# A change to a kernel

A Trainium2 kernel in raw Bass. Each change is traced through the code before it is run; then its result is given, and at the end why.

## The inputs

The reference program's inputs, by name, type and shape:

~~~text
dense_ctx: float32 [2048, 16]
ids: int32 [2048, 27]
tbl_0: float32 [1250, 128]
tbl_1: float32 [1250, 128]
tbl_2: float32 [125000, 128]
tbl_3: float32 [1250, 128]
tbl_4: float32 [1000, 128]
tbl_5: float32 [1000, 128]
tbl_6: float32 [12500, 128]
tbl_7: float32 [1250, 128]
tbl_8: float32 [1000, 128]
tbl_9: float32 [12500, 128]
tbl_10: float32 [1000, 128]
tbl_11: float32 [1000, 128]
tbl_12: float32 [12500, 128]
tbl_13: float32 [1250, 128]
tbl_14: float32 [1250, 128]
tbl_15: float32 [1250, 128]
tbl_16: float32 [12500, 128]
tbl_17: float32 [1000, 128]
tbl_18: float32 [12500, 128]
tbl_19: float32 [12500, 128]
tbl_20: float32 [1000, 128]
tbl_21: float32 [12500, 128]
tbl_22: float32 [1250, 128]
tbl_23: float32 [1000, 128]
tbl_24: float32 [1000, 128]
tbl_25: float32 [1000, 128]
tbl_26: float32 [12500, 128]
W_top1: float32 [367, 512]
b_top1: float32 [512]
W_top2: float32 [512, 256]
b_top2: float32 [256]
W_top3: float32 [256, 1]
~~~

## The kernel

This version passes the check below.

~~~python
import concourse.bass as bass
from concourse import mybir
from contextlib import ExitStack
import numpy as np
P = 128
FEATURES = 27
DIM = 128
DENSE = 16
HALVES = 2
MACRO = HALVES * P
N_ONE_HOT = 9
def feature_order(table_rows):
    smallest = sorted(range(len(table_rows)), key=lambda f: (table_rows[f], f))[:N_ONE_HOT]
    one_hot = sorted(smallest)
    return [f for f in range(len(table_rows)) if f not in one_hot], one_hot
def pair_rows(order):
    rows = []
    for j in range(1, len(order)):
        for i in range(j):
            lo, hi = min(order[i], order[j]), max(order[i], order[j])
            rows.append(hi * (hi - 1) // 2 + lo)
    return rows
def build(nc, dense, ids, ids_t, tables, w1, b1, w2, b2, w3, out):
    f32, f32r, i32 = mybir.dt.float32, mybir.dt.float32r, mybir.dt.int32
    ALU, ACT = mybir.AluOpType, mybir.ActivationFunctionType
    batch = ids.shape[0]
    MACROS = batch // MACRO
    gathered, one_hot = feature_order([t.shape[0] for t in tables])
    NG, NO = len(gathered), len(one_hot)
    CHUNKS = 8
    ROWS_P = tables[one_hot[0]].shape[0] // CHUNKS
    HID1, HID2 = w2.shape
    NI = FEATURES - 1
    BLOCK = 32
    NJ = FEATURES - 1
    QUADS = P // 4
    BANK = 512
    BANKS = 2
    QB = QUADS // BANKS
    PAIRS = FEATURES * NJ // 2
    K1 = PAIRS + DENSE + 1
    KC = -(-K1 // P)
    K_LAST = K1 - (KC - 1) * P
    N1, N2 = HID1 // P, HID2 // P
    XP, OHR = 4, 8
    TB = -(-NG // 4)
    UPM = 2 * TB + NO
    GROUPS = [(k, min(2, NO - k)) for k in range(0, NO, 2)]
    STEPS = [(k, n, c) for k, n in GROUPS for c in range(CHUNKS)]
    OPM = len(STEPS)
    HEAD = OHR
    EARLY = GROUPS[len(GROUPS) // 2][0]
    EARLY = GROUPS[len(GROUPS) // 2][0]
    ACT_PACKS = 19
    STAGES = 4
    EARLY_ROWS = 4 * (TB - 1)
    UNITS = MACROS + 1
    assert OPM % OHR == 0 and QB * NJ <= BANK and QUADS == BLOCK
    ctx = ExitStack()
    with ctx:
        def sb(name, shape, dt=f32):
            return ctx.enter_context(nc.sbuf_tensor(name, shape, dt))
        def sem(name):
            return ctx.enter_context(nc.semaphore(name))
        ident = sb("ident", [P, P])
        first_row = sb("first_row", [P, 1])
        table_hi = [sb(f"table_hi{k}", [P, CHUNKS, DIM], f32r) for k in range(NO)]
        table_lo = [sb(f"table_lo{k}", [P, CHUNKS, DIM], f32r) for k in range(NO)]
        index = [sb(f"index{h}", [P, FEATURES], i32) for h in range(HALVES)]
        rows = [sb(f"rows{h}", [P, NG * DIM]) for h in range(HALVES)]
        id_rows = sb("id_rows", [P, NO, MACRO], i32)
        id_steps = sb("id_steps", [P, NO, MACRO])
        hot = [sb(f"hot{s}", [P, 2, MACRO], f32r) for s in range(OHR)]
        waiting = sb("waiting", [P, NO, P])
        emb = [sb(f"emb{h}", [P, QUADS, 4, FEATURES]) for h in range(HALVES)]
        byj = sb("byj", [P, HALVES, NJ, BLOCK])
        free = [emb[1][:, :, :, :].rearrange("p q s f -> p (q s f)")[:, i * CHUNKS * DIM:(i + 1) * CHUNKS * DIM]
                for i in range(STAGES - 1)]
        free += [byj[:, :, :, :].rearrange("p h j i -> p (h j i)")[:, 0:CHUNKS * DIM]]
        stage = [f.rearrange("p (c d) -> p c d", c=CHUNKS) for f in free]
        feats = sb("feats", [P, HALVES, K1])
        feats_t = sb("feats_t", [P, KC, MACRO])
        w1_sb = sb("w1_sb", [P, KC, HID1])
        w2_sb = sb("w2_sb", [P, N1, HID2])
        b2_sb = sb("b2_sb", [P, N2])
        w3_sb = sb("w3_sb", [P, N2])
        h1 = sb("h1", [P, N1, MACRO])
        h2 = sb("h2", [P, N2, MACRO])
        y_row = sb("y_row", [1, MACRO])
        look = [ctx.enter_context(nc.psum_tensor(f"look{i}", [P, BANK], f32)) for i in range(XP)]
        prod = ctx.enter_context(nc.psum_tensor("prod", [P, BANKS, BANK], f32))
        mlp = [ctx.enter_context(nc.psum_tensor(f"mlp{i}", [P, BANK], f32)) for i in range(2)]
        zeroed = sem("zeroed")
        consts_made = sem("consts_made")
        pads_set = sem("pads_set")
        weights_in = sem("weights_in")
        stage_in = [sem(f"stage_in{s}") for s in range(STAGES)]
        hi_made = sem("hi_made")
        lo_made = sem("lo_made")
        index_in = [sem(f"index_in{h}") for h in range(HALVES)]
        gather_open = sem("gather_open")
        rows_in = [sem(f"rows_in{h}") for h in range(HALVES)]
        last_rows_in = [sem(f"last_rows_in{h}") for h in range(HALVES)]
        ids_in = sem("ids_in")
        steps_made = sem("steps_made")
        hot_made = sem("hot_made")
        hot_used = sem("hot_used")
        turned_rows = sem("turned_rows")
        look_read = sem("look_read")
        joined = sem("joined")
        prod_full = sem("prod_full")
        blocks_turned = sem("blocks_turned")
        pairs_packed = sem("pairs_packed")
        last_packed = sem("last_packed")
        dense_in = sem("dense_in")
        turned_full = sem("turned_full")
        turned_read = sem("turned_read")
        l1_full, l1_read = sem("l1_full"), sem("l1_read")
        l2_full, l2_read = sem("l2_full"), sem("l2_read")
        l3_full, l3_read = sem("l3_full"), sem("l3_read")
        y_out = sem("y_out")
        N_WEIGHTS = KC + 4
        block = ctx.enter_context(nc.Block())
        def is_first(m):
            return isinstance(m, int) and m == 0
        def uses(m):
            return NO + m * UPM
        def rows_at(m, h):
            return 0 if h == 0 else TB if is_last(m) else TB + EARLY
        def table_at(k):
            return TB + k if k < EARLY else 2 * TB + k
        def use_before(m, v):
            if v >= XP:
                return uses(m) + (v - XP + 1)
            if is_first(m):
                return max(k for k in range(NO) if k % XP == v % XP) + 1
            return uses(m - 1) + (max(x for x in range(UPM) if x % XP == v % XP) + 1)
        def is_last(m):
            return isinstance(m, int) and m == MACROS - 1
        def over_macros(engine, body):
            body(0)
            body(1)
            with engine.Fori(2, MACROS - 1) as m:
                body(m)
            body(MACROS - 1)
        @block.sync
        def _(sp):
            def load_index(m, h):
                if not is_first(m):
                    sp.wait_ge(turned_rows, (m - 1) * (2 * TB) + (h + 1) * TB)
                sp.dma_start(index[h][:, :], ids[bass.ds(m * MACRO + h * P, P), :]).then_inc(index_in[h], 16)
            def load_ids(m):
                if not is_first(m):
                    sp.wait_ge(steps_made, m)
                src = ids_t[bass.ds(m, 1), :, :]
                sp.dma_start(id_rows[0:ROWS_P, :, :], src.broadcast_to([ROWS_P, NO, MACRO])).then_inc(ids_in, 16)
            def load_stage(k):
                if k >= STAGES:
                    sp.wait_ge(lo_made, k - STAGES + 1)
                sp.dma_start(stage[k % STAGES][0:ROWS_P, :, :],
                             tables[one_hot[k]].rearrange("(p c) d -> p c d", c=CHUNKS)
                             ).then_inc(stage_in[k % STAGES], 16)
            def load_weights():
                for c in range(KC):
                    n = P if c < KC - 1 else K_LAST - 1
                    sp.dma_start(w1_sb[0:n, c, :], w1[c * P:c * P + n, :]).then_inc(weights_in, 16)
                sp.dma_start(w1_sb[K_LAST - 1:K_LAST, KC - 1, :], b1).then_inc(weights_in, 16)
                sp.dma_start(w2_sb[:, :, :], w2.rearrange("(c p) n -> p c n", p=P)).then_inc(weights_in, 16)
                sp.dma_start(b2_sb[:, :], b2).then_inc(weights_in, 16)
                sp.dma_start(w3_sb[:, :], w3).then_inc(weights_in, 16)
            def store_y(u, start, n):
                sp.wait_ge(l3_read, u)
                sp.dma_start(out[bass.ds(start, n), :].rearrange("b o -> o b"),
                             y_row[0:1, 0:n]).then_inc(y_out, 16)
            def macro(m, ids=True):
                if ids:
                    load_ids(m + 2)
                load_index(m + 1, 0)
                if not isinstance(m, int) or m >= 2:
                    store_y(m - 1, (m - 2) * MACRO, MACRO)
                load_index(m + 1, 1)
            load_index(0, 0)
            load_stage(0)
            load_ids(0)
            load_stage(1)
            load_index(0, 1)
            for k in range(2, NO):
                load_stage(k)
            load_ids(1)
            load_weights()
            macro(0)
            macro(1)
            with sp.Fori(2, MACROS - 2) as m:
                macro(m)
            macro(MACROS - 2, ids=False)
            store_y(MACROS - 2, (MACROS - 3) * MACRO, MACRO)
            store_y(MACROS - 1, (MACROS - 2) * MACRO, MACRO)
            for h in range(HALVES):
                store_y(MACROS + h, (MACROS - 1) * MACRO + h * P, P)
            sp.wait_ge(y_out, 16 * UNITS)
        @block.gpsimd
        def _(pool):
            nc.gpsimd.memset(ident[:, :], 0.0).then_inc(zeroed, 1)
            nc.gpsimd.iota(first_row[:, :], pattern=[[0, 1]], base=0, channel_multiplier=CHUNKS,
                           allow_small_or_imprecise_dtypes=True).then_inc(consts_made, 1)
            pool.wait_ge(zeroed, 1)
            nc.gpsimd.affine_select(out=ident[:, :], in_=ident[:, :], compare_op=ALU.not_equal, fill=1.0,
                                    base=0, pattern=[[-1, P]], channel_multiplier=1).then_inc(consts_made, 1)
            def gather_macro(m):
                for h in range(HALVES):
                    pool.wait_ge(index_in[h], m * 16 + 16)
                    if not is_first(m):
                        pool.wait_ge(turned_rows, (m - 1) * (2 * TB) + (h + 1) * TB)
                    pool.sem_inc(gather_open, 1)
                    for g, f in enumerate(gathered):
                        nc.gpsimd.indirect_dma_start(
                            out=rows[h][:, g * DIM:(g + 1) * DIM], out_offset=None, in_=tables[f],
                            in_offset=bass.IndirectOffsetOnAxis(ap=index[h][:, f:f + 1], axis=0),
                        ).then_inc(rows_in[h] if g < EARLY_ROWS else last_rows_in[h], 16)
            over_macros(pool, gather_macro)
        @block.tensor
        def _(pe):
            pe.wait_ge(consts_made, 2)
            pe.wait_ge(pads_set, 2)
            def open_look(m, v):
                pe.wait_ge(look_read, use_before(m, v))
                return look[v % XP]
            def turn_rows(m, h):
                pe.wait_ge(rows_in[h], (m + 1) * (16 * EARLY_ROWS))
                for t in range(TB):
                    if t == TB - 1:
                        pe.wait_ge(last_rows_in[h], (m + 1) * (16 * (NG - EARLY_ROWS)))
                    bank = open_look(m, rows_at(m, h) + t)
                    for g in range(min(4, NG - 4 * t)):
                        at = (4 * t + g) * DIM
                        last = nc.tensor.transpose(bank[:, g * P:(g + 1) * P], rows[h][:, at:at + DIM], ident[:, :])
                    last.then_inc(turned_rows, 1)
            def look_up(m, open_bank, first_table, last_table):
                for x, (k, n, c) in enumerate(STEPS):
                    if not first_table <= k < last_table:
                        continue
                    if c == 0:
                        bank = [open_bank(k + i) for i in range(n)]
                        if is_first(m):
                            pe.wait_ge(lo_made, k + n)
                    pe.wait_ge(hot_made, m * OPM + (x + 1))
                    for i in range(n):
                        seen = hot[x % OHR][0:ROWS_P, i, :]
                        nc.tensor.matmul(bank[i][:, 0:MACRO], table_hi[k + i][0:ROWS_P, c, :], seen,
                                         start=(c == 0), stop=False)
                        last = nc.tensor.matmul(bank[i][:, 0:MACRO], table_lo[k + i][0:ROWS_P, c, :], seen,
                                                start=False, stop=(c == CHUNKS - 1))
                    last.then_inc(hot_used, 1)
            def first_bank_of(k):
                if k >= XP:
                    pe.wait_ge(look_read, k - XP + 1)
                return look[k % XP]
            def products(m, h):
                if not (is_first(m) and h == 0):
                    pe.wait_ge(blocks_turned, m * 2 + h)
                for q in range(QUADS):
                    bank = prod[:, q // QB, 0:NJ * QB].rearrange("p (j q) -> p j q", q=QB)
                    for s in range(4):
                        last = nc.tensor.matmul(bank[BLOCK * s:BLOCK * s + NI, :, q % QB],
                                                emb[h][:, q, s, 0:NI], emb[h][:, q, s, 1:FEATURES],
                                                start=True, stop=True, tile_position=(0, BLOCK * s))
                last.then_inc(prod_full, 1)
            def turn_feats(u, halves, dense_tiles, first=False):
                pe.wait_ge(pairs_packed, u)
                pe.wait_ge(dense_in, dense_tiles * 16)
                for c in range(KC):
                    if c == 2 and not first:
                        pe.wait_ge(l3_read, u - 1)
                    n = min(P, K1 - c * P)
                    for h in halves:
                        at = (c % 2) * MACRO + h * P
                        last = nc.tensor.transpose(mlp[c // 2][0:n, at:at + P], feats[:, h, c * P:c * P + n], ident[:, :])
                    if c % 2 == 1 or c == KC - 1:
                        last.then_inc(turned_full, 1)
            def layer1(u, lo, hi):
                pe.wait_ge(turned_read, u * 2)
                for n in range(N1):
                    for c in range(KC):
                        k = P if c < KC - 1 else K_LAST
                        last = nc.tensor.matmul(mlp[n // 2][:, (n % 2) * MACRO + lo:(n % 2) * MACRO + hi],
                                                w1_sb[0:k, c, n * P:(n + 1) * P], feats_t[0:k, c, lo:hi],
                                                start=(c == 0), stop=(c == KC - 1))
                    if n % 2 == 1:
                        last.then_inc(l1_full, 1)
            def layer2(u, lo, hi):
                pe.wait_ge(l1_read, u * 2)
                for n in range(N2):
                    for c in range(N1):
                        last = nc.tensor.matmul(mlp[0][:, n * MACRO + lo:n * MACRO + hi],
                                                w2_sb[:, c, n * P:(n + 1) * P], h1[:, c, lo:hi],
                                                start=(c == 0), stop=(c == N1 - 1))
                last.then_inc(l2_full, 1)
            def layer3(u, lo, hi):
                pe.wait_ge(l2_read, u)
                for c in range(N2):
                    last = nc.tensor.matmul(mlp[1][0:1, lo:hi], w3_sb[:, c:c + 1], h2[:, c, lo:hi],
                                            start=(c == 0), stop=(c == N2 - 1))
                last.then_inc(l3_full, 1)
            def last_half(h):
                u, lo, hi = MACROS + h, h * P, (h + 1) * P
                if h == HALVES - 1:
                    pe.wait_ge(last_packed, 1)
                turn_feats(u, [h], MACROS)
                layer1(u, lo, hi)
                layer2(u, lo, hi)
                layer3(u, lo, hi)
            def macro(m):
                first, last = is_first(m), is_last(m)
                turn_rows(m, 0)
                if not isinstance(m, int) or m >= 2:
                    layer3(m - 1, 0, MACRO)
                pe.wait_ge(look_read, uses(m) + TB)
                products(m, 0)
                if not first:
                    turn_feats(m, range(HALVES), m, isinstance(m, int) and m == 1)
                if not last:
                    look_up(m + 1, lambda k: open_look(m, table_at(k)), 0, EARLY)
                if not first:
                    if isinstance(m, int):
                        pe.wait_ge(weights_in, 16 * N_WEIGHTS)
                    layer1(m, 0, MACRO)
                if not last:
                    turn_rows(m, 1)
                    look_up(m + 1, lambda k: open_look(m, table_at(k)), EARLY, NO)
                if not first:
                    layer2(m, 0, MACRO)
                if last:
                    layer3(m, 0, MACRO)
                    last_half(0)
                    turn_rows(m, 1)
                pe.wait_ge(look_read, uses(m) + (rows_at(m, 1) + TB))
                pe.wait_ge(joined, m + 1)
                products(m, 1)
            look_up(0, first_bank_of, 0, NO)
            over_macros(pe, macro)
            last_half(1)
        def pack(copy, halves, j):
            at = j * (j - 1) // 2
            return copy(feats[:, halves[0]:halves[1], at:at + j], byj[:, halves[0]:halves[1], j - 1, 0:j])
        @block.scalar
        def _(act):
            def load_dense(m):
                if not is_first(m):
                    act.wait_ge(turned_full, m * 2)
                act.dma_start(feats[:, :, PAIRS:PAIRS + DENSE],
                              dense[bass.ds(m * MACRO, MACRO), :].rearrange("(h p) e -> p h e", p=P)
                              ).then_inc(dense_in, 16)
            def round_tables(k, n):
                for t in range(k, k + n):
                    act.wait_ge(stage_in[t % STAGES], 16 * (t // STAGES + 1))
                    nc.scalar.copy(table_hi[t][0:ROWS_P, :, :], stage[t % STAGES][0:ROWS_P, :, :]).then_inc(hi_made, 1)
            def copy_turned(m, h):
                for t in range(TB):
                    n = min(4, NG - 4 * t)
                    act.wait_ge(turned_rows, m * (2 * TB) + (h * TB + t + 1))
                    nc.scalar.copy(emb[h][:, :, :, 4 * t:4 * t + n].rearrange("p q s f -> p f s q"),
                                   look[(rows_at(m, h) + t) % XP][:, 0:n * P].rearrange("p (f s q) -> p f s q", s=4, q=QUADS)
                                   ).then_inc(look_read, 1)
            def copy_looked_up(m, bank_of, first_table, last_table):
                if first_table == 0 and not is_first(m):
                    act.wait_ge(joined, m)
                for g, (k, n) in enumerate(GROUPS):
                    if not first_table <= k < last_table:
                        continue
                    if is_first(m) and g + 1 < len(GROUPS):
                        round_tables(*GROUPS[g + 1])
                    act.wait_ge(hot_used, m * OPM + (g + 1) * CHUNKS)
                    for i in range(k, k + n):
                        bank = look[bank_of(i) % XP]
                        nc.scalar.copy(emb[0][:, :, :, NG + i].rearrange("p q s -> p s q"),
                                       bank[:, 0:P].rearrange("p (s q) -> p s q", s=4))
                        nc.scalar.copy(waiting[:, i, :], bank[:, P:MACRO]).then_inc(look_read, 1)
            def relu1(u, lo, hi):
                for i in range(2):
                    act.wait_ge(l1_full, u * 2 + (i - 1))
                    nc.scalar.activation(h1[:, 2 * i:2 * i + 2, lo:hi],
                                         mlp[i][:, :].rearrange("p (n b) -> p n b", n=2)[:, :, lo:hi],
                                         ACT.Relu).then_inc(l1_read, 1)
            def relu2(u, lo, hi):
                act.wait_ge(l2_full, u)
                for n in range(N2):
                    done = nc.scalar.activation(h2[:, n, lo:hi], mlp[0][:, n * MACRO + lo:n * MACRO + hi], ACT.Relu,
                                                bias=b2_sb[:, n:n + 1])
                done.then_inc(l2_read, 1)
            def macro(m):
                first, last = is_first(m), is_last(m)
                copy_turned(m, 0)
                if not first:
                    load_dense(m)
                if not last:
                    copy_looked_up(m + 1, table_at, 0, EARLY)
                if not first:
                    relu1(m, 0, MACRO)
                if not last:
                    copy_turned(m, 1)
                    copy_looked_up(m + 1, table_at, EARLY, NO)
                if not first:
                    if isinstance(m, int):
                        act.wait_ge(weights_in, 16 * N_WEIGHTS)
                    relu2(m, 0, MACRO)
                if last:
                    relu1(MACROS, 0, P)
                    relu2(MACROS, 0, P)
                    copy_turned(m, 1)
            load_dense(0)
            round_tables(*GROUPS[0])
            copy_looked_up(0, lambda k: k, 0, NO)
            over_macros(act, macro)
            act.wait_ge(blocks_turned, MACROS * 2)
            for j in range(ACT_PACKS, NJ + 1):
                done = pack(nc.scalar.copy, (1, 2), j)
            done.then_inc(last_packed, 1)
            relu1(UNITS, P, MACRO)
            relu2(UNITS, P, MACRO)
        @block.vector
        def _(dve):
            nc.vector.memset(prod[:, :, :], 0.0).then_inc(pads_set, 1)
            nc.vector.memset(feats[:, :, K1 - 1:K1], 1.0).then_inc(pads_set, 1)
            dve.wait_ge(consts_made, 2)
            def make_steps(m):
                dve.wait_ge(ids_in, m * 16 + 16)
                if not is_first(m):
                    dve.wait_ge(hot_made, m * OPM)
                nc.vector.tensor_scalar(id_steps[0:ROWS_P, :, :], id_rows[0:ROWS_P, :, :],
                                        first_row[0:ROWS_P, 0:1], None, ALU.subtract).then_inc(steps_made, 1)
                dve.wait_ge(steps_made, m + 1)
            def make_rest(k, n):
                for t in range(k, k + n):
                    dve.wait_ge(hi_made, t + 1)
                    nc.vector.tensor_tensor(table_lo[t][0:ROWS_P, :, :], stage[t % STAGES][0:ROWS_P, :, :],
                                            table_hi[t][0:ROWS_P, :, :].bitcast(f32),
                                            ALU.subtract).then_inc(lo_made, 1)
            def make_hot(m, first_step, last_step):
                for x in range(first_step, last_step):
                    k, n, c = STEPS[x]
                    if is_first(m) and c == 0:
                        make_rest(k, n)
                    if not (is_first(m) and x < OHR):
                        dve.wait_ge(hot_used, m * OPM + (x - OHR + 1))
                    nc.vector.tensor_scalar(hot[x % OHR][0:ROWS_P, 0:n, :], id_steps[0:ROWS_P, k:k + n, :],
                                            float(c), None, ALU.is_equal).then_inc(hot_made, 1)
            def copy_feats_t(u, lo, hi):
                dve.wait_ge(turned_full, u * 2 - 1)
                nc.vector.tensor_copy(feats_t[:, 0:2, lo:hi],
                                      mlp[0][:, :].rearrange("p (c b) -> p c b", c=2)[:, :, lo:hi]).then_inc(turned_read, 1)
                dve.wait_ge(turned_full, u * 2)
                nc.vector.tensor_copy(feats_t[0:K_LAST, 2, lo:hi], mlp[1][0:K_LAST, lo:hi]).then_inc(turned_read, 1)
            def turn_blocks(m, h):
                dve.wait_ge(prod_full, m * 2 + (h + 1))
                if h == 0 and not is_first(m):
                    dve.wait_ge(pairs_packed, m)
                nc.vector.transpose(byj[:, h, :, :],
                                    prod[:, :, 0:NJ * QB].rearrange("p b (j q) -> p j b q", q=QB)
                                    ).then_inc(blocks_turned, 1)
            def pack_pairs(tiles, halves, end):
                dve.wait_ge(blocks_turned, tiles)
                for j in range(1, end):
                    done = pack(nc.vector.tensor_copy, halves, j)
                done.then_inc(pairs_packed, 1)
            def join_waiting(m):
                dve.wait_ge(look_read, uses(m))
                if not is_first(m):
                    dve.wait_ge(prod_full, m * 2)
                nc.vector.tensor_copy(emb[1][:, :, :, NG:FEATURES].rearrange("p q s f -> p f s q"),
                                      waiting[:, :, :].rearrange("p f (s q) -> p f s q", s=4)).then_inc(joined, 1)
            def copy_y(u, lo, hi, first=False):
                if not first:
                    dve.wait_ge(y_out, u * 16 - 16)
                dve.wait_ge(l3_full, u)
                nc.vector.tensor_copy(y_row[0:1, 0:hi - lo], mlp[1][0:1, lo:hi]).then_inc(l3_read, 1)
            def macro(m, steps=True):
                if not is_first(m):
                    turn_blocks(m - 1, 1)
                    pack_pairs(m * 2, (0, 2), NJ + 1)
                if not isinstance(m, int) or m >= 2:
                    copy_y(m - 1, 0, MACRO, isinstance(m, int) and m == 2)
                join_waiting(m)
                turn_blocks(m, 0)
                if not is_first(m):
                    copy_feats_t(m, 0, MACRO)
                if not is_last(m):
                    make_hot(m + 1, HEAD, OPM)
                if steps:
                    make_steps(m + 2)
                    make_hot(m + 2, 0, HEAD)
            make_steps(0)
            make_hot(0, 0, OPM)
            make_steps(1)
            make_hot(1, 0, HEAD)
            for m in range(3):
                macro(m)
            with dve.Fori(3, MACROS - 2) as m:
                macro(m)
            macro(MACROS - 2, steps=False)
            macro(MACROS - 1, steps=False)
            pack_pairs(MACROS * 2 - 1, (0, 1), NJ + 1)
            copy_y(MACROS - 1, 0, MACRO)
            copy_feats_t(MACROS, 0, P)
            copy_y(MACROS, 0, P)
            turn_blocks(MACROS - 1, 1)
            pack_pairs(MACROS * 2, (1, 2), ACT_PACKS)
            copy_feats_t(UNITS, P, MACRO)
            copy_y(UNITS, P, MACRO)
def kernel(**inputs):
    import concourse.bacc as bacc
    from concourse.bass_utils import run_bass_kernel_spmd
    nc = bacc.Bacc("TRN2", target_bir_lowering=False, num_devices=1)
    arrays = {}
    def give(name, array):
        array = np.ascontiguousarray(array)
        arrays[f"in_{name}"] = array
        return nc.dram_tensor(f"in_{name}", array.shape, mybir.dt.from_np(array.dtype), kind="ExternalInput").ap()
    tables = [np.asarray(inputs[f"tbl_{f}"]) for f in range(FEATURES)]
    gathered, one_hot = feature_order([t.shape[0] for t in tables])
    w1 = np.asarray(inputs["W_top1"])
    pairs = FEATURES * (FEATURES - 1) // 2
    rows = pair_rows(gathered + one_hot) + list(range(pairs, w1.shape[0]))
    ids = np.asarray(inputs["ids"])
    out = nc.dram_tensor("out_0", (ids.shape[0], 1), mybir.dt.float32, kind="ExternalOutput").ap()
    build(nc, give("dense", inputs["dense_ctx"]), give("ids", ids), give("ids_t", ids[:, one_hot].reshape(-1, MACRO, len(one_hot)).transpose(0, 2, 1)),
          [give(f"tbl_{f}", t) for f, t in enumerate(tables)],
          give("w1", w1[rows]), give("b1", np.asarray(inputs["b_top1"]).reshape(1, -1)),
          give("w2", inputs["W_top2"]), give("b2", np.asarray(inputs["b_top2"]).reshape(-1, P).T),
          give("w3", np.asarray(inputs["W_top3"]).reshape(-1, P).T), out)
    return run_bass_kernel_spmd(nc, [arrays], core_ids=[0]).results[0]["out_0"]
~~~

## The check

Each version is built for the chip and then run in the instruction-level simulator with its race detector on. The run must end, and the outputs must be finite and agree with the reference within bounds. A version can fail by a data race, a semaphore race, a deadlock, NaN or inf, wrong values, a read of memory that it has not written, or a refusal by the build. The simulator fills memory that was never written with NaN and refuses most reads of bytes that still belong to an earlier tile.

## Change 1, to the kernel above

~~~diff
--- before.py
+++ after.py
@@ -45,7 +45,7 @@
     XP, OHR = 4, 8
     TB = -(-NG // 4)
     UPM = 2 * TB + NO
-    GROUPS = [(k, min(2, NO - k)) for k in range(0, NO, 2)]
+    GROUPS = ([(0, 1)] if NO % 2 else []) + [(k, 2) for k in range(NO % 2, NO, 2)]
     STEPS = [(k, n, c) for k, n in GROUPS for c in range(CHUNKS)]
     OPM = len(STEPS)
     HEAD = OHR
@@ -54,7 +54,7 @@
     ACT_PACKS = 19
     STAGES = 4
     EARLY_ROWS = 4 * (TB - 1)
-    UNITS = MACROS + 1
+    N_IDS = 2
     assert OPM % OHR == 0 and QB * NJ <= BANK and QUADS == BLOCK
     ctx = ExitStack()
     with ctx:
@@ -90,6 +90,7 @@
         look = [ctx.enter_context(nc.psum_tensor(f"look{i}", [P, BANK], f32)) for i in range(XP)]
         prod = ctx.enter_context(nc.psum_tensor("prod", [P, BANKS, BANK], f32))
         mlp = [ctx.enter_context(nc.psum_tensor(f"mlp{i}", [P, BANK], f32)) for i in range(2)]
+        half_banks = [[mlp[1], mlp[0]], [look[0], look[1]]]
         zeroed = sem("zeroed")
         consts_made = sem("consts_made")
         pads_set = sem("pads_set")
@@ -101,6 +102,7 @@
         gather_open = sem("gather_open")
         rows_in = [sem(f"rows_in{h}") for h in range(HALVES)]
         last_rows_in = [sem(f"last_rows_in{h}") for h in range(HALVES)]
+        first_ids_in = sem("first_ids_in")
         ids_in = sem("ids_in")
         steps_made = sem("steps_made")
         hot_made = sem("hot_made")
@@ -137,23 +139,25 @@
             return uses(m - 1) + (max(x for x in range(UPM) if x % XP == v % XP) + 1)
         def is_last(m):
             return isinstance(m, int) and m == MACROS - 1
-        def over_macros(engine, body):
+        def over_macros(engine, body, last_body=None):
             body(0)
             body(1)
             with engine.Fori(2, MACROS - 1) as m:
                 body(m)
-            body(MACROS - 1)
+            (last_body or body)(MACROS - 1)
         @block.sync
         def _(sp):
             def load_index(m, h):
                 if not is_first(m):
                     sp.wait_ge(turned_rows, (m - 1) * (2 * TB) + (h + 1) * TB)
                 sp.dma_start(index[h][:, :], ids[bass.ds(m * MACRO + h * P, P), :]).then_inc(index_in[h], 16)
+            def load_first_ids(first, last, arrived):
+                sp.dma_start(id_rows[0:ROWS_P, first:last, :],
+                             ids_t[0:1, first:last, :].broadcast_to([ROWS_P, last - first, MACRO])).then_inc(arrived, 16)
             def load_ids(m):
-                if not is_first(m):
-                    sp.wait_ge(steps_made, m)
-                src = ids_t[bass.ds(m, 1), :, :]
-                sp.dma_start(id_rows[0:ROWS_P, :, :], src.broadcast_to([ROWS_P, NO, MACRO])).then_inc(ids_in, 16)
+                sp.wait_ge(steps_made, m + (N_IDS - 1))
+                sp.dma_start(id_rows[0:ROWS_P, :, :],
+                             ids_t[bass.ds(m, 1), :, :].broadcast_to([ROWS_P, NO, MACRO])).then_inc(ids_in, 16)
             def load_stage(k):
                 if k >= STAGES:
                     sp.wait_ge(lo_made, k - STAGES + 1)
@@ -168,21 +172,22 @@
                 sp.dma_start(w2_sb[:, :, :], w2.rearrange("(c p) n -> p c n", p=P)).then_inc(weights_in, 16)
                 sp.dma_start(b2_sb[:, :], b2).then_inc(weights_in, 16)
                 sp.dma_start(w3_sb[:, :], w3).then_inc(weights_in, 16)
-            def store_y(u, start, n):
-                sp.wait_ge(l3_read, u)
-                sp.dma_start(out[bass.ds(start, n), :].rearrange("b o -> o b"),
-                             y_row[0:1, 0:n]).then_inc(y_out, 16)
+            def store_y(u, halves=0):
+                sp.wait_ge(l3_read, u + halves)
+                sp.dma_start(out[bass.ds((u - 1) * MACRO, MACRO), :].rearrange("b o -> o b"),
+                             y_row[0:1, :]).then_inc(y_out, 16)
             def macro(m, ids=True):
                 if ids:
                     load_ids(m + 2)
                 load_index(m + 1, 0)
                 if not isinstance(m, int) or m >= 2:
-                    store_y(m - 1, (m - 2) * MACRO, MACRO)
+                    store_y(m - 1)
                 load_index(m + 1, 1)
             load_index(0, 0)
             load_stage(0)
-            load_ids(0)
+            load_first_ids(0, GROUPS[0][1], first_ids_in)
             load_stage(1)
+            load_first_ids(GROUPS[0][1], NO, ids_in)
             load_index(0, 1)
             for k in range(2, NO):
                 load_stage(k)
@@ -193,11 +198,10 @@
             with sp.Fori(2, MACROS - 2) as m:
                 macro(m)
             macro(MACROS - 2, ids=False)
-            store_y(MACROS - 2, (MACROS - 3) * MACRO, MACRO)
-            store_y(MACROS - 1, (MACROS - 2) * MACRO, MACRO)
-            for h in range(HALVES):
-                store_y(MACROS + h, (MACROS - 1) * MACRO + h * P, P)
-            sp.wait_ge(y_out, 16 * UNITS)
+            store_y(MACROS - 2)
+            store_y(MACROS - 1)
+            store_y(MACROS, halves=1)
+            sp.wait_ge(y_out, 16 * MACROS)
         @block.gpsimd
         def _(pool):
             nc.gpsimd.memset(ident[:, :], 0.0).then_inc(zeroed, 1)
@@ -265,80 +269,117 @@
                                                 emb[h][:, q, s, 0:NI], emb[h][:, q, s, 1:FEATURES],
                                                 start=True, stop=True, tile_position=(0, BLOCK * s))
                 last.then_inc(prod_full, 1)
-            def turn_feats(u, halves, dense_tiles, first=False):
+            def turn_chunk(c, h, bank, at):
+                n = min(P, K1 - c * P)
+                return nc.tensor.transpose(bank[0:n, at:at + P], feats[:, h, c * P:c * P + n], ident[:, :])
+            def unit1(bank, at, n, lo, hi):
+                for c in range(KC):
+                    k = P if c < KC - 1 else K_LAST
+                    done = nc.tensor.matmul(bank[:, at:at + hi - lo], w1_sb[0:k, c, n * P:(n + 1) * P],
+                                            feats_t[0:k, c, lo:hi], start=(c == 0), stop=(c == KC - 1))
+                return done
+            def unit2(bank, at, n, lo, hi):
+                for c in range(N1):
+                    done = nc.tensor.matmul(bank[:, at:at + hi - lo], w2_sb[:, c, n * P:(n + 1) * P],
+                                            h1[:, c, lo:hi], start=(c == 0), stop=(c == N1 - 1))
+                return done
+            def unit3(bank, lo, hi):
+                for c in range(N2):
+                    done = nc.tensor.matmul(bank[0:1, 0:hi - lo], w3_sb[:, c:c + 1], h2[:, c, lo:hi],
+                                            start=(c == 0), stop=(c == N2 - 1))
+                return done
+            def turn_feats(u, first=False):
                 pe.wait_ge(pairs_packed, u)
-                pe.wait_ge(dense_in, dense_tiles * 16)
+                pe.wait_ge(dense_in, u * 16)
                 for c in range(KC):
                     if c == 2 and not first:
                         pe.wait_ge(l3_read, u - 1)
-                    n = min(P, K1 - c * P)
-                    for h in halves:
-                        at = (c % 2) * MACRO + h * P
-                        last = nc.tensor.transpose(mlp[c // 2][0:n, at:at + P], feats[:, h, c * P:c * P + n], ident[:, :])
+                    for h in range(HALVES):
+                        last = turn_chunk(c, h, mlp[c // 2], (c % 2) * MACRO + h * P)
                     if c % 2 == 1 or c == KC - 1:
                         last.then_inc(turned_full, 1)
-            def layer1(u, lo, hi):
+            def layer1(u):
                 pe.wait_ge(turned_read, u * 2)
                 for n in range(N1):
-                    for c in range(KC):
-                        k = P if c < KC - 1 else K_LAST
-                        last = nc.tensor.matmul(mlp[n // 2][:, (n % 2) * MACRO + lo:(n % 2) * MACRO + hi],
-                                                w1_sb[0:k, c, n * P:(n + 1) * P], feats_t[0:k, c, lo:hi],
-                                                start=(c == 0), stop=(c == KC - 1))
+                    last = unit1(mlp[n // 2], (n % 2) * MACRO, n, 0, MACRO)
                     if n % 2 == 1:
                         last.then_inc(l1_full, 1)
-            def layer2(u, lo, hi):
+            def layer2(u):
                 pe.wait_ge(l1_read, u * 2)
                 for n in range(N2):
-                    for c in range(N1):
-                        last = nc.tensor.matmul(mlp[0][:, n * MACRO + lo:n * MACRO + hi],
-                                                w2_sb[:, c, n * P:(n + 1) * P], h1[:, c, lo:hi],
-                                                start=(c == 0), stop=(c == N1 - 1))
+                    last = unit2(mlp[0], n * MACRO, n, 0, MACRO)
                 last.then_inc(l2_full, 1)
-            def layer3(u, lo, hi):
+            def layer3(u):
                 pe.wait_ge(l2_read, u)
-                for c in range(N2):
-                    last = nc.tensor.matmul(mlp[1][0:1, lo:hi], w3_sb[:, c:c + 1], h2[:, c, lo:hi],
-                                            start=(c == 0), stop=(c == N2 - 1))
-                last.then_inc(l3_full, 1)
-            def last_half(h):
-                u, lo, hi = MACROS + h, h * P, (h + 1) * P
-                if h == HALVES - 1:
+                unit3(mlp[1], 0, MACRO).then_inc(l3_full, 1)
+            def turn_half(h):
+                pe.wait_ge(pairs_packed, MACROS + h)
+                if h == 1:
                     pe.wait_ge(last_packed, 1)
-                turn_feats(u, [h], MACROS)
-                layer1(u, lo, hi)
-                layer2(u, lo, hi)
-                layer3(u, lo, hi)
+                pe.wait_ge(dense_in, MACROS * 16)
+                for c in range(KC):
+                    last = turn_chunk(c, h, half_banks[h][0], c * P)
+                last.then_inc(turned_full, 1)
+            def layer1_half(h):
+                pe.wait_ge(turned_read, (MACROS - 1) * 2 + (h + 1))
+                for n in range(N1):
+                    last = unit1(half_banks[h][1], n * P, n, h * P, (h + 1) * P)
+                last.then_inc(l1_full, 1)
+            def layer2_half(h):
+                pe.wait_ge(l1_read, (MACROS - 1) * 2 + (h + 1))
+                for n in range(N2):
+                    last = unit2(half_banks[h][0], n * P, n, h * P, (h + 1) * P)
+                last.then_inc(l2_full, 1)
+            def layer3_half(h):
+                pe.wait_ge(l2_read, MACROS + h)
+                unit3(half_banks[h][1], h * P, (h + 1) * P).then_inc(l3_full, 1)
+            def open_tile1(m):
+                pe.wait_ge(look_read, uses(m) + (rows_at(m, 1) + TB))
+                pe.wait_ge(joined, m + 1)
             def macro(m):
-                first, last = is_first(m), is_last(m)
+                first = is_first(m)
                 turn_rows(m, 0)
                 if not isinstance(m, int) or m >= 2:
-                    layer3(m - 1, 0, MACRO)
+                    layer3(m - 1)
                 pe.wait_ge(look_read, uses(m) + TB)
                 products(m, 0)
                 if not first:
-                    turn_feats(m, range(HALVES), m, isinstance(m, int) and m == 1)
-                if not last:
-                    look_up(m + 1, lambda k: open_look(m, table_at(k)), 0, EARLY)
+                    turn_feats(m, isinstance(m, int) and m == 1)
+                look_up(m + 1, lambda k: open_look(m, table_at(k)), 0, EARLY)
                 if not first:
                     if isinstance(m, int):
                         pe.wait_ge(weights_in, 16 * N_WEIGHTS)
-                    layer1(m, 0, MACRO)
-                if not last:
-                    turn_rows(m, 1)
-                    look_up(m + 1, lambda k: open_look(m, table_at(k)), EARLY, NO)
+                    layer1(m)
+                turn_rows(m, 1)
                 if not first:
-                    layer2(m, 0, MACRO)
-                if last:
-                    layer3(m, 0, MACRO)
-                    last_half(0)
-                    turn_rows(m, 1)
-                pe.wait_ge(look_read, uses(m) + (rows_at(m, 1) + TB))
-                pe.wait_ge(joined, m + 1)
+                    layer2(m)
+                look_up(m + 1, lambda k: open_look(m, table_at(k)), EARLY, NO)
+                open_tile1(m)
                 products(m, 1)
+            def last_macro(m):
+                turn_rows(m, 0)
+                layer3(m - 1)
+                pe.wait_ge(look_read, uses(m) + TB)
+                products(m, 0)
+                turn_feats(m)
+                layer1(m)
+                turn_rows(m, 1)
+                layer2(m)
+                turn_half(0)
+                open_tile1(m)
+                products(m, 1)
+                pe.wait_ge(turned_read, (MACROS - 1) * 2 + 1)
+                layer3(m)
+                layer1_half(0)
+                turn_half(1)
+                layer1_half(1)
+                pe.wait_ge(l3_read, m)
+                layer2_half(0)
+                layer2_half(1)
+                layer3_half(0)
+                layer3_half(1)
             look_up(0, first_bank_of, 0, NO)
-            over_macros(pe, macro)
-            last_half(1)
+            over_macros(pe, macro, last_macro)
         def pack(copy, halves, j):
             at = j * (j - 1) // 2
             return copy(feats[:, halves[0]:halves[1], at:at + j], byj[:, halves[0]:halves[1], j - 1, 0:j])
@@ -367,68 +408,85 @@
                 for g, (k, n) in enumerate(GROUPS):
                     if not first_table <= k < last_table:
                         continue
-                    if is_first(m) and g + 1 < len(GROUPS):
-                        round_tables(*GROUPS[g + 1])
+                    if is_first(m) and g + 2 < len(GROUPS):
+                        round_tables(*GROUPS[g + 2])
                     act.wait_ge(hot_used, m * OPM + (g + 1) * CHUNKS)
                     for i in range(k, k + n):
                         bank = look[bank_of(i) % XP]
                         nc.scalar.copy(emb[0][:, :, :, NG + i].rearrange("p q s -> p s q"),
                                        bank[:, 0:P].rearrange("p (s q) -> p s q", s=4))
                         nc.scalar.copy(waiting[:, i, :], bank[:, P:MACRO]).then_inc(look_read, 1)
-            def relu1(u, lo, hi):
+            def relu1(u):
                 for i in range(2):
                     act.wait_ge(l1_full, u * 2 + (i - 1))
-                    nc.scalar.activation(h1[:, 2 * i:2 * i + 2, lo:hi],
-                                         mlp[i][:, :].rearrange("p (n b) -> p n b", n=2)[:, :, lo:hi],
-                                         ACT.Relu).then_inc(l1_read, 1)
-            def relu2(u, lo, hi):
+                    nc.scalar.activation(h1[:, 2 * i:2 * i + 2, :].rearrange("p n b -> p (n b)"),
+                                         mlp[i][:, :], ACT.Relu).then_inc(l1_read, 1)
+            def relu2(u):
                 act.wait_ge(l2_full, u)
                 for n in range(N2):
-                    done = nc.scalar.activation(h2[:, n, lo:hi], mlp[0][:, n * MACRO + lo:n * MACRO + hi], ACT.Relu,
+                    done = nc.scalar.activation(h2[:, n, :], mlp[0][:, n * MACRO:(n + 1) * MACRO], ACT.Relu,
                                                 bias=b2_sb[:, n:n + 1])
                 done.then_inc(l2_read, 1)
+            def relu1_half(h):
+                act.wait_ge(l1_full, (MACROS - 1) * 2 + (h + 1))
+                nc.scalar.activation(h1[:, :, h * P:(h + 1) * P],
+                                     half_banks[h][1][:, 0:N1 * P].rearrange("p (n b) -> p n b", n=N1),
+                                     ACT.Relu).then_inc(l1_read, 1)
+            def relu2_half(h):
+                act.wait_ge(l2_full, MACROS + h)
+                for n in range(N2):
+                    done = nc.scalar.activation(h2[:, n, h * P:(h + 1) * P], half_banks[h][0][:, n * P:(n + 1) * P],
+                                                ACT.Relu, bias=b2_sb[:, n:n + 1])
+                done.then_inc(l2_read, 1)
             def macro(m):
-                first, last = is_first(m), is_last(m)
+                first = is_first(m)
                 copy_turned(m, 0)
                 if not first:
                     load_dense(m)
-                if not last:
-                    copy_looked_up(m + 1, table_at, 0, EARLY)
+                copy_looked_up(m + 1, table_at, 0, EARLY)
                 if not first:
-                    relu1(m, 0, MACRO)
-                if not last:
-                    copy_turned(m, 1)
-                    copy_looked_up(m + 1, table_at, EARLY, NO)
+                    relu1(m)
+                copy_turned(m, 1)
                 if not first:
                     if isinstance(m, int):
                         act.wait_ge(weights_in, 16 * N_WEIGHTS)
-                    relu2(m, 0, MACRO)
-                if last:
-                    relu1(MACROS, 0, P)
-                    relu2(MACROS, 0, P)
-                    copy_turned(m, 1)
+                    relu2(m)
+                copy_looked_up(m + 1, table_at, EARLY, NO)
+            def last_macro(m):
+                copy_turned(m, 0)
+                load_dense(m)
+                relu1(m)
+                copy_turned(m, 1)
+                relu2(m)
+                act.wait_ge(blocks_turned, MACROS * 2)
+                for j in range(ACT_PACKS, NJ + 1):
+                    done = pack(nc.scalar.copy, (1, 2), j)
+                done.then_inc(last_packed, 1)
+                relu1_half(0)
+                relu1_half(1)
+                relu2_half(0)
+                relu2_half(1)
             load_dense(0)
-            round_tables(*GROUPS[0])
+            for group in GROUPS[:2]:
+                round_tables(*group)
             copy_looked_up(0, lambda k: k, 0, NO)
-            over_macros(act, macro)
-            act.wait_ge(blocks_turned, MACROS * 2)
-            for j in range(ACT_PACKS, NJ + 1):
-                done = pack(nc.scalar.copy, (1, 2), j)
-            done.then_inc(last_packed, 1)
-            relu1(UNITS, P, MACRO)
-            relu2(UNITS, P, MACRO)
+            over_macros(act, macro, last_macro)
         @block.vector
         def _(dve):
             nc.vector.memset(prod[:, :, :], 0.0).then_inc(pads_set, 1)
             nc.vector.memset(feats[:, :, K1 - 1:K1], 1.0).then_inc(pads_set, 1)
             dve.wait_ge(consts_made, 2)
-            def make_steps(m):
-                dve.wait_ge(ids_in, m * 16 + 16)
+            def make_steps(m, first_table=0, last_table=NO):
+                if is_first(m) and first_table == 0:
+                    dve.wait_ge(first_ids_in, 16)
+                else:
+                    dve.wait_ge(ids_in, m * 16 + 16)
                 if not is_first(m):
                     dve.wait_ge(hot_made, m * OPM)
-                nc.vector.tensor_scalar(id_steps[0:ROWS_P, :, :], id_rows[0:ROWS_P, :, :],
+                nc.vector.tensor_scalar(id_steps[0:ROWS_P, first_table:last_table, :],
+                                        id_rows[0:ROWS_P, first_table:last_table, :],
                                         first_row[0:ROWS_P, 0:1], None, ALU.subtract).then_inc(steps_made, 1)
-                dve.wait_ge(steps_made, m + 1)
+                dve.wait_ge(steps_made, m + (N_IDS if last_table == NO else 1))
             def make_rest(k, n):
                 for t in range(k, k + n):
                     dve.wait_ge(hi_made, t + 1)
@@ -440,16 +498,26 @@
                     k, n, c = STEPS[x]
                     if is_first(m) and c == 0:
                         make_rest(k, n)
+                        if k == 0:
+                            make_steps(0, 0, n)
+                        elif k == GROUPS[1][0]:
+                            make_steps(0, k, NO)
                     if not (is_first(m) and x < OHR):
                         dve.wait_ge(hot_used, m * OPM + (x - OHR + 1))
                     nc.vector.tensor_scalar(hot[x % OHR][0:ROWS_P, 0:n, :], id_steps[0:ROWS_P, k:k + n, :],
                                             float(c), None, ALU.is_equal).then_inc(hot_made, 1)
-            def copy_feats_t(u, lo, hi):
+            def copy_feats_t(u):
                 dve.wait_ge(turned_full, u * 2 - 1)
-                nc.vector.tensor_copy(feats_t[:, 0:2, lo:hi],
-                                      mlp[0][:, :].rearrange("p (c b) -> p c b", c=2)[:, :, lo:hi]).then_inc(turned_read, 1)
+                nc.vector.tensor_copy(feats_t[:, 0:2, :].rearrange("p c b -> p (c b)"), mlp[0][:, :]).then_inc(turned_read, 1)
                 dve.wait_ge(turned_full, u * 2)
-                nc.vector.tensor_copy(feats_t[0:K_LAST, 2, lo:hi], mlp[1][0:K_LAST, lo:hi]).then_inc(turned_read, 1)
+                nc.vector.tensor_copy(feats_t[0:K_LAST, 2, :], mlp[1][0:K_LAST, 0:MACRO]).then_inc(turned_read, 1)
+            def copy_half(h):
+                dve.wait_ge(turned_full, (MACROS - 1) * 2 + (h + 1))
+                bank = half_banks[h][0]
+                nc.vector.tensor_copy(feats_t[:, 0:2, h * P:(h + 1) * P],
+                                      bank[:, 0:2 * P].rearrange("p (c b) -> p c b", c=2))
+                nc.vector.tensor_copy(feats_t[0:K_LAST, 2, h * P:(h + 1) * P],
+                                      bank[0:K_LAST, 2 * P:3 * P]).then_inc(turned_read, 1)
             def turn_blocks(m, h):
                 dve.wait_ge(prod_full, m * 2 + (h + 1))
                 if h == 0 and not is_first(m):
@@ -468,27 +536,32 @@
                     dve.wait_ge(prod_full, m * 2)
                 nc.vector.tensor_copy(emb[1][:, :, :, NG:FEATURES].rearrange("p q s f -> p f s q"),
                                       waiting[:, :, :].rearrange("p f (s q) -> p f s q", s=4)).then_inc(joined, 1)
-            def copy_y(u, lo, hi, first=False):
+            def copy_y(u, first=False):
                 if not first:
                     dve.wait_ge(y_out, u * 16 - 16)
                 dve.wait_ge(l3_full, u)
-                nc.vector.tensor_copy(y_row[0:1, 0:hi - lo], mlp[1][0:1, lo:hi]).then_inc(l3_read, 1)
-            def macro(m, steps=True):
+                nc.vector.tensor_copy(y_row[0:1, :], mlp[1][0:1, 0:MACRO]).then_inc(l3_read, 1)
+            def copy_half_y(h):
+                dve.wait_ge(l3_full, MACROS + h)
+                if h == 0:
+                    dve.wait_ge(y_out, (MACROS - 1) * 16)
+                nc.vector.tensor_copy(y_row[0:1, h * P:(h + 1) * P], half_banks[h][1][0:1, 0:P]).then_inc(l3_read, 1)
+            def tile_starts(m):
                 if not is_first(m):
                     turn_blocks(m - 1, 1)
                     pack_pairs(m * 2, (0, 2), NJ + 1)
                 if not isinstance(m, int) or m >= 2:
-                    copy_y(m - 1, 0, MACRO, isinstance(m, int) and m == 2)
+                    copy_y(m - 1, isinstance(m, int) and m == 2)
                 join_waiting(m)
+                if not is_first(m):
+                    copy_feats_t(m)
                 turn_blocks(m, 0)
-                if not is_first(m):
-                    copy_feats_t(m, 0, MACRO)
-                if not is_last(m):
-                    make_hot(m + 1, HEAD, OPM)
+            def macro(m, steps=True):
+                tile_starts(m)
+                make_hot(m + 1, HEAD, OPM)
                 if steps:
                     make_steps(m + 2)
                     make_hot(m + 2, 0, HEAD)
-            make_steps(0)
             make_hot(0, 0, OPM)
             make_steps(1)
             make_hot(1, 0, HEAD)
@@ -497,15 +570,15 @@
             with dve.Fori(3, MACROS - 2) as m:
                 macro(m)
             macro(MACROS - 2, steps=False)
-            macro(MACROS - 1, steps=False)
+            tile_starts(MACROS - 1)
             pack_pairs(MACROS * 2 - 1, (0, 1), NJ + 1)
-            copy_y(MACROS - 1, 0, MACRO)
-            copy_feats_t(MACROS, 0, P)
-            copy_y(MACROS, 0, P)
+            copy_half(0)
             turn_blocks(MACROS - 1, 1)
             pack_pairs(MACROS * 2, (1, 2), ACT_PACKS)
-            copy_feats_t(UNITS, P, MACRO)
-            copy_y(UNITS, P, MACRO)
+            copy_y(MACROS - 1)
+            copy_half(1)
+            copy_half_y(0)
+            copy_half_y(1)
 def kernel(**inputs):
     import concourse.bacc as bacc
     from concourse.bass_utils import run_bass_kernel_spmd
~~~

### Trace

1. Hunks in order.
 - GROUPS puts the single table first. UNITS goes; N_IDS = 2 comes.
 - `half_banks` aliases mlp[1]/mlp[0] and look[0]/look[1]; a new semaphore `first_ids_in` is added.
 - `over_macros` takes a last body.
 - SP: the first ids load is split, `load_ids` counts are shifted, and the last tile is stored once.
 - PE: unit helpers, half functions, `layer2` moved before the second `look_up`, and `last_macro`.
 - ACT: rounding runs two groups ahead, relu2 moves earlier, half relus and `last_macro` are added.
 - DVE: `make_steps` moves inside `make_hot(0)`, `copy_feats_t` precedes `turn_blocks(m, 0)`, and a new tail is written.

2. Constants. NG = 18, NO = 9, TB = 5, UPM = 19. GROUPS = (0,1),(1,2),(3,2),(5,2),(7,2), so OPM = 40, still a multiple of 8, and EARLY = 3. In a macro the look uses are rows 0..4, tables 0..2 at 5..7, rows at 8..12, tables 3..8 at 13..18. These are 19 distinct slots in issue order. In the last macro rows sit at 0..4 and 5..9.

3. Does the opening rounding deadlock with four stages? ACT rounds tables 0,1,2 first; stages 0..2 load without waits. At g=0 it rounds 3 and 4; stage 4 needs `lo_made` 1, which DVE gives at x=0 after `hi_made` 1. At g=1 it rounds 5 and 6, needing `lo_made` 2 and 3, given at x=8 from `hi_made` 3. At g=2 it rounds 7 and 8, needing 4 and 5, given at x=16 from `hi_made` 5, which ACT reached at g=0. PE opens table 4 at `look_read` 1, tables 5,6 at 2,3, and tables 7,8 at 4,5; each is copied by ACT one group behind. The chain advances at every trip.

4. Split ids. `load_first_ids(0, 1, first_ids_in)` and `load_first_ids(1, 9, ids_in)` write disjoint table columns. At x=0 `make_steps(0, 0, 1)` waits `first_ids_in` 16, then `steps_made` 1. At x=8 (k=1=GROUPS[1][0]) `make_steps(0, 1, NO)` waits `ids_in` 16, then `steps_made` 2. Could `ids_in` 16 be met by the next load? `load_ids(1)` waits `steps_made` 2, so only one DMA is in flight. Generally make_steps(m) leaves m+2, `load_ids(m)` waits m+1, and `ids_in` becomes 16(m+1). Each agrees. Steps x=0..7 read only table 0, and x≥8 read what the second call wrote. `first_row` is covered by `consts_made` 2.

5. Hot slots: x=0..7 fill one half, x=8..15 both; PE reads `i < n`. The reuse wait `hot_used` m*40+x-7 is unchanged, and no unwritten half is read.

6. Regular macro, m=1 then a middle m. PE: turn_rows 0, layer3(m-1), products 0, turn_feats, early tables, layer1, turn_rows 1, layer2, late tables, products 1. ACT: copy 0, load_dense, early tables, relu1, copy 1, relu2, late tables. Same order on both.
 The deepest row wait in turn_rows 1 is v=12: uses+9, meaning rows 0, three tables and one copied row. ACT reaches that after relu1, whose layer1 is already issued. v=13,14 need +11 at most, met inside copy 1. v=17,18 need +15, met by the copy of tables 3 and 4.

7. DVE order in `tile_starts`: turn_blocks(m-1,1), pack, copy_y, join, copy_feats_t, turn_blocks(m,0). Is there a cycle through `turned_full`? turn_feats(m) wants `pairs_packed` m, `dense_in` 16m and `l3_read` m-1, all produced earlier. products(m,0) precedes it and, from DVE, needs only `blocks_turned` 2m. products(m,1) wants 2m+1, issued after copy_feats_t. No cycle. ACT's wait on `joined` m+1 is met before copy_feats_t.

8. mlp banks in a regular macro: turn_feats overwrites mlp[0] after relu2(m-1), through layer3's `l2_read`, and mlp[1] after `l3_read`. layer1 waits `turned_read` 2m; layer2 waits `l1_read` 2m. Every change of user of a bank has a wait, so no two engines share one.

9. Last macro, L = MACROS-1, M = MACROS. `turn_half(0)` writes mlp[1] columns 0..383. Its old content is layer1(L), read by relu1; `layer2` waited `l1_read` 2L. It sets `turned_full` 2L+1, and `copy_half(0)` waits exactly that.
 Does DVE's earlier `pack_pairs(2M-1, (0, 1), ...)` overwrite feats under turn_feats(L)? products(L,0) precedes turn_feats, so `blocks_turned` alone would not order it. The moved `copy_feats_t(L)` waits `turned_full` 2L on DVE before that pack, which orders it.

10. PE then runs products(L,1) and waits `turned_read` 2L+1 before `layer3(m)` rewrites mlp[1]: read finished. layer3 waits `l2_read` L, so relu2(L) has left mlp[0] before `layer1_half(0)` fills it with 4*128 columns. `turn_half(1)` uses look[0], last used by row v=8; look[1] had v=5 and v=9. `open_tile1` waited uses(L)+10, all ten copied. Both banks are free.

11. `layer2_half(0)` rewrites mlp[1]: `pe.wait_ge(l3_read, m)` proves copy_y(L) has read it. `layer2_half(1)` rewrites look[0] after `turned_read` 2M. `layer3_half(0)` rewrites mlp[0] after relu1_half(0), through `l1_read` 2L+1, and `layer3_half(1)` rewrites look[1] after `l1_read` 2M. relu2_half(0) reads mlp[1] while PE is in look[0]. No shared bank.

12. Tail counts. `l1_full` 2L+1, 2M; `l2_full` and `l2_read` M, M+1; `l3_full` L, M, M+1; `pairs_packed` L, M, M+1. Each wait names these. Tail progress: DVE copy_half(0), turn_blocks(L,1) (products issued), pack, copy_y(L) (layer3 needs relu2, which ACT runs before its `blocks_turned` 2M wait), copy_half(1) (needs `last_packed`, already reachable). PE's `l3_read` L wait comes from copy_y, before copy_half(1). No loop.

13. SBUF in the tail. h1, h2 and feats_t are split by half; each half is written after the whole-tile reader, since `l1_full`, `l2_full` and `turned_full` come from later PE work and the Trainium skill says matmuls complete in program order. ACT packs columns j≥19 of half 1, DVE j<19: disjoint. Only the second copy of copy_half increments; VectorE is strict FIFO by the skill, and the next Vector readers do not touch feats_t.

14. Output. `copy_half_y(0)` waits `y_out` 16L, so the earlier store has read y_row; the halves are disjoint. `store_y(MACROS, halves=1)` waits `l3_read` M+1, and the final wait 16*MACROS matches one store per tile. Offsets (u-1)*MACRO match the old ones.

15. Weights: ACT's `weights_in` wait left the last body, but m=1 already waited on that queue before the bias read. No name UNITS or `last_half` remains. Operands are element-aligned; relu1 merges contiguous dimensions.

16. Weighing: no fault was met. The riskiest access is the DVE pack of half 0 into feats while turn_feats(L) may read it; `dve.wait_ge(turned_full, u * 2)` in `copy_feats_t` closes it. Next is look[0]/look[1] reuse, closed by `open_tile1`. The forecast is that the version passes.

Verdict before the run: it passes the check (chance of passing: 90 in 100).

### Result

The version passed the check.

## Why change 1 passed

A near version failed with a semaphore race:

~~~text
SemaphoreRace: DVE (I-3270) waits for semaphore $117 ids_in >= 16, which can be met by SP (I-54) (incremented it to 16) and also by SP (I-56) (incremented it to 32): on hardware the wait may pass after either.
~~~

From that version to this one (the hunks that bear on the fault; 2 others are left out):

~~~diff
--- before.py
+++ after.py
@@ -103,4 +103,5 @@
         rows_in = [sem(f"rows_in{h}") for h in range(HALVES)]
         last_rows_in = [sem(f"last_rows_in{h}") for h in range(HALVES)]
+        first_ids_in = sem("first_ids_in")
         ids_in = sem("ids_in")
         steps_made = sem("steps_made")
@@ -151,7 +152,7 @@
                     sp.wait_ge(turned_rows, (m - 1) * (2 * TB) + (h + 1) * TB)
                 sp.dma_start(index[h][:, :], ids[bass.ds(m * MACRO + h * P, P), :]).then_inc(index_in[h], 16)
-            def load_first_ids(first, last):
+            def load_first_ids(first, last, arrived):
                 sp.dma_start(id_rows[0:ROWS_P, first:last, :],
-                             ids_t[0:1, first:last, :].broadcast_to([ROWS_P, last - first, MACRO])).then_inc(ids_in, 16)
+                             ids_t[0:1, first:last, :].broadcast_to([ROWS_P, last - first, MACRO])).then_inc(arrived, 16)
             def load_ids(m):
                 sp.wait_ge(steps_made, m + (N_IDS - 1))
@@ -185,7 +186,7 @@
             load_index(0, 0)
             load_stage(0)
-            load_first_ids(0, GROUPS[0][1])
+            load_first_ids(0, GROUPS[0][1], first_ids_in)
             load_stage(1)
-            load_first_ids(GROUPS[0][1], NO)
+            load_first_ids(GROUPS[0][1], NO, ids_in)
             load_index(0, 1)
             for k in range(2, NO):
@@ -476,6 +477,9 @@
             nc.vector.memset(feats[:, :, K1 - 1:K1], 1.0).then_inc(pads_set, 1)
             dve.wait_ge(consts_made, 2)
-            def make_steps(m, first_table=0, last_table=NO, part=0):
-                dve.wait_ge(ids_in, (m + part) * 16 + 16 if is_first(m) else m * 16 + 16 * N_IDS)
+            def make_steps(m, first_table=0, last_table=NO):
+                if is_first(m) and first_table == 0:
+                    dve.wait_ge(first_ids_in, 16)
+                else:
+                    dve.wait_ge(ids_in, m * 16 + 16)
                 if not is_first(m):
                     dve.wait_ge(hot_made, m * OPM)
~~~

The easiest place to break was the split first load of the ids. `load_first_ids(0, GROUPS[0][1], first_ids_in)` and `load_first_ids(GROUPS[0][1], NO, ids_in)` are issued by SP with only `load_stage(1)` between them and no wait that orders their completions. In the near version both incremented `ids_in`, so two DMAs in flight fed one semaphore. The first `make_steps` waited `ids_in >= 16`, and the message says that SP I-54 or I-56 could meet it. These are the two first-id loads: SP issues them before any `load_ids`, so theirs are the increments to 16 and 32. If the second landed first, DVE could subtract from table 0's ids before they arrived.

The deciding rule comes from the message, and the Trainium skill's DMA page supports it: completion is not FIFO per issuing engine, and two loads in flight with unordered completions need separate semaphores when a wait counts only one of them.

Here the first call runs `dve.wait_ge(first_ids_in, 16)`, which one DMA alone can meet. The second runs `dve.wait_ge(ids_in, m * 16 + 16)`, that is 16. The next increment of `ids_in` is `load_ids(1)`, held by `sp.wait_ge(steps_made, m + (N_IDS - 1))`, that is 2, which follows the second `make_steps`. From there each `load_ids(m)` waits `steps_made` m+1, so one load at a time feeds `ids_in`.

The trace in hindsight. The forecast was right, and step 4 decided it: separate semaphores, with `load_ids(1)` held at `steps_made` 2. Step 16 ranked the feats pack as riskiest; the near version's fault lay in the ids.

Step 12 holds. Its words "copy_half(1) (needs `last_packed`, already reachable)" name an indirect need: `copy_half(1)` waits `turned_full` 2M, which PE raises in `turn_half(1)` after its own wait for `last_packed`.

The pass settles the simulator's view of the bank reuse in steps 10 and 11; it settles nothing about the chip.

To carry over. When one DMA load is split into two that may be in flight together, check that each partial wait names a semaphore the other load does not raise, and that the next load on it is ordered after the wait or after the increments that the wait counts.
